# A change to a kernel

A Trainium2 kernel in raw Bass. Each change is traced through the code before it is run; then its result is given, and at the end why.

## The inputs

From the reference program:

~~~python
kernel_name = 'mk_cond_resid_d2_seqx_r2_25264b'
_drawn_inputs = setup_inputs
def setup_inputs(seed: int=0):
    np.random.seed(seed)
    _w = jnp.asarray
    def _rec_inputs():
        import jax
        import jax.numpy as jnp
        _rk = jax.random.key(seed)
        x = -7.109e-05 + 0.9999 * jax.random.normal(jax.random.fold_in(_rk, 1), (32, 512, 512), jnp.float32)
        _lenS = 512 - jax.random.randint(jax.random.fold_in(_rk, 7), (32,), 0, max(1, 512 // 4) + 1, jnp.int32)
        _lenS2 = 512 - jax.random.randint(jax.random.fold_in(_rk, 8), (32,), 0, max(1, 512 // 4) + 1, jnp.int32)
        itok_B_0_8 = jax.random.randint(jax.random.fold_in(_rk, 11), (32,), 0, 9, jnp.int32)
        itok_B_0_30 = jax.random.randint(jax.random.fold_in(_rk, 12), (32,), 0, 31, jnp.int32)
        return (x, itok_B_0_8, itok_B_0_30)
    x, itok_B_0_8, itok_B_0_30 = _rec_inputs()
    def _L0_cond_setup():
        import jax, jax.numpy as jnp
        import numpy as np
        LN_EPS = 1e-05
        key = jax.random.key(seed)
        ks = jax.random.split(key, 8)
        B, S, H, A, L = (32, 1024, 512, 128, 10)
        return {'hidden_states': jax.random.normal(ks[0], (B, S, H), dtype=jnp.float32), 'language_ids': jax.random.randint(ks[1], (B,), 0, L, dtype=jnp.int64), 'W1': jax.random.normal(ks[2], (L, H, A), dtype=jnp.float32) * (1.0 / np.sqrt(H)), 'b1': jnp.zeros((L, A), dtype=jnp.float32), 'W2': jax.random.normal(ks[3], (L, A, H), dtype=jnp.float32) * (1.0 / np.sqrt(A)), 'b2': jnp.zeros((L, H), dtype=jnp.float32), 'gamma': jnp.ones((L, H), dtype=jnp.float32), 'beta': jnp.zeros((L, H), dtype=jnp.float32)}
    _L0_cond_all = _L0_cond_setup()
    _L0_cond_in = {k: v for k, v in _L0_cond_all.items() if k in ('W1', 'b1', 'W2', 'b2', 'gamma', 'beta')}
    del _L0_cond_all
    def _L1_cond_setup():
        import jax, jax.numpy as jnp
        import numpy as np
        C, I, O = (32, 512, 512)
        B, T = (64, 256)
        key = jax.random.key(seed)
        kx, kc, kw, kb = jax.random.split(key, 4)
        x = jax.random.normal(kx, (B, T, I), dtype=jnp.float32)
        cat_ids = jax.random.randint(kc, (B,), 0, C)
        W = 0.02 * jax.random.normal(kw, (C, I, O), dtype=jnp.float32)
        b = jnp.zeros((C, O), dtype=jnp.float32)
        return {'x': x, 'cat_ids': cat_ids, 'W': W, 'b': b}
    _L1_cond_all = _L1_cond_setup()
    _L1_cond_in = {k: v for k, v in _L1_cond_all.items() if k in ('W', 'b')}
    del _L1_cond_all
    return {'x': x, 'itok_B_0_8': itok_B_0_8, 'itok_B_0_30': itok_B_0_30, 'L0_cond_W1': _L0_cond_in['W1'], 'L0_cond_b1': _L0_cond_in['b1'], 'L0_cond_W2': _L0_cond_in['W2'], 'L0_cond_b2': _L0_cond_in['b2'], 'L0_cond_gamma': _L0_cond_in['gamma'], 'L0_cond_beta': _L0_cond_in['beta'], 'L1_cond_W': _L1_cond_in['W'], 'L1_cond_b': _L1_cond_in['b']}
def setup_inputs(seed=0):
    import zlib
    import numpy as np
    out = dict(_drawn_inputs(seed))
    spreads = {'L0_cond_b1': (0.0, 0.1),
     'L0_cond_b2': (0.0, 0.1),
     'L0_cond_gamma': (1.0, 0.2),
     'L0_cond_beta': (0.0, 0.1),
     'L1_cond_b': (0.0, 0.1)}
    factors = {}
    for name, (base, spread) in spreads.items():
        noise = np.random.default_rng([zlib.crc32(name.encode()), seed]).standard_normal(out[name].shape)
        drawn = base * np.exp(spread * noise) if base else spread * noise
        out[name] = jnp.asarray(drawn.astype(out[name].dtype))
    for name, factor in factors.items():
        out[name] = (out[name] * factor).astype(out[name].dtype)
    return out
~~~

## The kernel

This version passes the check below. Parts that the changes do not touch are left out, as marked.

~~~python
import concourse.bass as bass
from concourse import mybir
from contextlib import ExitStack
class Step:
    def __init__(self, h, p):
        self.h, self.p = h, p
    def sample(self, back):
        return 2 * self.h + (self.p - back)
    def pairs(self, back):
        return self.h + (self.p - back) // 2
    def count(self, per, back, more):
        return (2 * per) * self.h + (per * (self.p - back) + more)
    def since(self, k):
        return 2 * self.h + self.p >= k if isinstance(self.h, int) else k <= 2
def adapter_then_conditional_linear(nc, x, lang_ids, cat_ids, W1, b1, W2, b2, gamma, beta, W, b, out):
    F32 = mybir.dt.float32
    F32R = mybir.dt.float32r
    I32 = mybir.dt.int32
    ALU = mybir.AluOpType
    ACT = mybir.ActivationFunctionType
    S, T, H = x.shape
    L, _, A = W1.shape
    G = W.shape[0]
    P = 128
    NT = T // P
    NC = H // P
    NP = 2 * NC + 1
    EPS = 1e-5
    assert A == P and NT == 4 and NC == 4 and S % 2 == 0
    NQ, SQ = 4, 32
    NB = T // SQ
    x_rows = x.rearrange("s (t p) h -> s p t h", p=P)
# ... lines 33 to 36 left out
    def quad(n):
        return slice(n * SQ, (n + 1) * SQ)
    ctx = ExitStack()
    with ctx:
        def sb(name, shape, dt=F32):
            return ctx.enter_context(nc.sbuf_tensor(name, shape, dt))
        def bank(name):
            return ctx.enter_context(nc.psum_tensor(name, [P, 512], F32))
        def sem(name):
            return ctx.enter_context(nc.semaphore(name))
        x_tok = [sb(f"x_tok{i}", [P, NT, H]) for i in range(2)]
        w1_raw = [sb(f"w1_raw{i}", [P, NC, A]) for i in range(2)]
        w2_raw = [sb(f"w2_raw{i}", [P, H]) for i in range(2)]
        w_raw = [sb(f"w_raw{i}", [P, NC, H]) for i in range(2)]
        b2_bc = [sb(f"b2_bc{i}", [P, H]) for i in range(2)]
        b_bc = [sb(f"b_bc{i}", [P, H]) for i in range(2)]
        params = [sb(f"params{i}", [P, NP]) for i in range(2)]
        x_quad = [sb(f"x_quad{i}", [P, NB, NC * SQ]) for i in range(2)]
        xT = [sb(f"xT{i}", [P, NC, T]) for i in range(2)]
        w2_hi = [sb(f"w2_hi{i}", [P, H], F32R) for i in range(2)]
        w2_lo = [sb(f"w2_lo{i}", [P, H], F32R) for i in range(2)]
        hT_hi = sb("hT_hi", [P, T], F32R)
# ... lines 59 to 73 left out
        out_half = [sb(f"out_half{i}", [P, NT // 2, H]) for i in range(2)]
# ... lines 75 to 83 left out
        d_bank = [bank(f"d_bank{i}") for i in range(2)]
        o_bank = [bank(f"o_bank{i}") for i in range(2)]
# ... lines 86 to 88 left out
        def norm_bank(k, c):
            return y_bank[c - 2] if c >= 2 and not k.since(2) else n_bank[c % 2]
        def by_chunk(k):
            return k.since(2) and not (isinstance(k.h, int) and k.h == S // 2)
        def down_bank(t):
            return [d_bank[1], *y_bank, d_bank[0]][t]
        lang_in = sem("lang_in")
        cat_in = sem("cat_in")
        rows_in = sem("rows_in")
        first_x_in = sem("first_x_in")
        first_b1_in = sem("first_b1_in")
        xq_in = [sem(f"xq_in{i}") for i in range(2)]
        x_in = [sem(f"x_in{i}") for i in range(2)]
        w1_in = [sem(f"w1_in{i}") for i in range(2)]
        w2_in = [sem(f"w2_in{i}") for i in range(2)]
        b2_in = [sem(f"b2_in{i}") for i in range(2)]
        params_in = [sem(f"params_in{i}") for i in range(2)]
        w_in = [sem(f"w_in{i}") for i in range(2)]
        b_in = [sem(f"b_in{i}") for i in range(2)]
# ... lines 108 to 111 left out
        down_done = sem("down_done")
# ... lines 113 to 118 left out
        relu_done = sem("relu_done")
# ... lines 120 to 124 left out
        xT_done = sem("xT_done")
        x1_done = sem("x1_done")
# ... lines 127 to 136 left out
        diag_done = sem("diag_done")
        x_b2_done = sem("x_b2_done")
        w_lo_done = sem("w_lo_done")
        OUT_CREDIT = 2
        STORE_CREDIT = 16
        block = ctx.enter_context(nc.Block())
        @block.sync
        def _(sp):
            def sample_id(which, s, count):
                return sp.value_load(ids[0:1, which, bass.ds(s, 1)], min_val=0, max_val=count - 1)
            def load_x_quads(s, p):
                for n in (0, 1):
                    sp.dma_start(x_quad[p][quad(n), :, :],
                                 x_quads[bass.ds(s, 1), n].rearrange("o j b f -> j (o b) f")
                                 ).then_inc(xq_in[p], 16)
            def load_x(s, p):
                sp.dma_start(x_tok[p][:, :, :], x_rows[bass.ds(s, 1)].rearrange("o p t h -> p (o t) h")
                             ).then_inc(x_in[p], 16)
# ... lines 155 to 169 left out
            def load_b(g, p):
                sp.dma_start(b_bc[p][:, :], b[bass.ds(g, 1)].to_broadcast([P, H])).then_inc(b_in[p], 16)
            def store(k, back, half, lo=0, hi=2):
                sp.wait_ge(out_done, k.count(NT, back, 2 * half + hi + OUT_CREDIT))
                dst = out_rows[bass.ds(k.sample(back), 1)].rearrange("o p t h -> p (o t) h")
                sp.dma_start(dst[:, 2 * half + lo:2 * half + hi, :], out_half[half][:, lo:hi, :]
                             ).then_inc(stored[half], 16)
            def step(h, p, loads=True, w_load=True, turn=True, linear=True):
                k, q = Step(h, p), 1 - p
                if loads:
                    lang = sample_id(0, k.sample(-1), L)
                if w_load:
                    cat_w = sample_id(1, k.sample(0), G)
                if turn:
                    cat_b = sample_id(1, k.sample(1), G)
                if loads:
                    sp.wait_ge(xT_done, k.count(NC, 0, 0))
                    load_x_quads(k.sample(-1), q)
                    sp.wait_ge(y_done, k.count(NT, 0, 0))
                    load_w2(lang, q)
                if w_load:
                    if k.since(2):
                        sp.wait_ge(w_lo_done, k.count(NC, 1, 0))
                    load_w(cat_w, p)
                if loads:
# ... lines 195 to 197 left out
                if turn:
                    if k.since(2):
                        sp.wait_ge(out_done, k.count(NT, 2, OUT_CREDIT))
                    load_b(cat_b, q)
                if linear:
                    store(k, 2, 0)
                if loads:
                    sp.wait_ge(x1_lo_done, k.count(NC, 0, 0))
                    load_params(lang, q)
                if linear:
# ... lines 208 to 226 left out
            sp.dma_start(params[0][:, 0:2 * NC],
                         param_table[:, bass.ds(lang0, 1), 0:2 * NC].rearrange("p o n -> p (o n)")
                         ).then_inc(params_in[0], 16)
            load_params(lang1, 1)
            step(0, 1, linear=False)
            with sp.Fori(1, S // 2 - 1) as h:
                step(h, 0)
                step(h, 1)
            step(S // 2 - 1, 0)
            step(S // 2 - 1, 1, loads=False)
            step(S // 2, 0, loads=False, w_load=False)
            last = Step(S // 2, 1)
            store(last, 2, 0)
            store(last, 2, 1, 0, 1)
            store(last, 2, 1, 1, 2)
            sp.wait_ge(stored[0], 16 * S + STORE_CREDIT)
            sp.wait_ge(stored[1], 16 * (S + 1) + STORE_CREDIT)
        @block.gpsimd
        def _(pool):
# ... lines 246 to 250 left out
            def low_w2(p, count):
                pool.wait_ge(w2_hi_done, count)
                pool.tensor_tensor(w2_lo[p][:, :], w2_raw[p][:, :], w2_hi[p][:, :].bitcast(F32),
                                   ALU.subtract).then_inc(w2_lo_done, 1)
            def step(h, p, adapter=True, turn=True, follow=True):
                k, q = Step(h, p), 1 - p
                def plus_identity():
                    pool.wait_ge(w_in[q], 16 * k.pairs(1) + 16)
                    raw = w_raw[q][:, :, :]
                    blocks = bass.AP(raw.tensor, raw.offset, [[NC * H, P], [H + 1, NC], [NC, P]])
# ... lines 261 to 263 left out
                def plus_b2(t):
                    if t == 0:
                        pool.wait_ge(x_in[p], 16 * k.pairs(0) + 16)
                        pool.wait_ge(b2_in[p], 16 * k.pairs(0) + 16)
                        if not k.since(2):
                            pool.wait_ge(first_xT_turned, k.count(NC, 0, NC))
                    pool.tensor_tensor(x_tok[p][:, t, :], x_tok[p][:, t, :], b2_bc[p][:, :],
                                       ALU.add).then_inc(x_b2_done, 1)
                def low_w(c):
                    if c % 2 == 0:
                        pool.wait_ge(w_hi_done, k.count(2, 1, c // 2 + 1))
                    pool.tensor_tensor(w_lo[q][:, c, :], w_raw[q][:, c, :],
                                       w_hi[q][:, c, :].bitcast(F32), ALU.subtract).then_inc(w_lo_done, 1)
# ... lines 277 to 288 left out
                else:
# ... lines 290 to 292 left out
                        plus_b2(0)
                        plus_b2(1)
                    if turn:
                        for c in range(NC):
                            low_w(c)
                    if adapter:
                        plus_b2(2)
                        plus_b2(3)
                if follow:
                    low_w2(q, k.count(1, -1, 1))
            pool.wait_ge(ident_done, 3)
            step(0, 0, turn=False, follow=False)
            step(0, 1)
            with pool.Fori(1, S // 2 - 1) as h:
                step(h, 0)
                step(h, 1)
            step(S // 2 - 1, 0)
            step(S // 2 - 1, 1, follow=False)
            step(S // 2, 0, adapter=False, follow=False)
        @block.scalar
        def _(act):
            def high_w2(p, pairs, k=None):
                act.wait_ge(w2_in[p], 16 * pairs + 16)
                if k is not None and k.since(1):
                    act.wait_ge(down_done, k.count(NT, 0, 0))
                act.activation(w2_hi[p][:, :], w2_raw[p][:, :], ACT.Copy).then_inc(w2_hi_done, 1)
            def high_w2_of_next(k):
                high_w2(1 - k.p, k.pairs(-1), k)
            def normalise(k, t):
                if t == 0:
                    act.wait_ge(rstd_done, k.count(1, 0, 0))
                    if k.since(2):
                        act.wait_ge(nT_done, k.count(NC, 1, 0))
                dst, src = norm[:, t, :], y[:, t, :]
                if by_chunk(k):
                    dst, src = (dst.rearrange("p (c f) -> p c f", c=NC), src.rearrange("p (f c) -> p c f", c=NC))
                act.activation(dst, src, ACT.Identity, scale=rstd[:, t:t + 1],
                               bias=neg_mean_rstd[:, t:t + 1]).then_inc(norm_done, 1)
            def high_w(k, c):
                q = 1 - k.p
                if c == 0:
                    if k.since(2):
                        act.wait_ge(out_done, k.count(NT, 2, OUT_CREDIT))
                    act.wait_ge(diag_done, k.count(1, 0, 0))
                act.activation(w_hi[q][:, c:c + 2, :], w_raw[q][:, c:c + 2, :], ACT.Copy).then_inc(w_hi_done, 1)
            def high_x1(k, c):
                q = 1 - k.p
                if c == 0:
                    act.wait_ge(params_in[q], 16 * k.pairs(1) + 16)
                act.wait_ge(x1_done, k.count(NC, 1, c + 1))
                act.activation(x1T_hi[q][:, c, :], norm_bank(k, c)[:, :], ACT.Identity,
                               bias=params[q][:, NC + c:NC + c + 1]).then_inc(x1_hi_done, 1)
            def relu(k):
                act.wait_ge(up_done, k.count(1, 0, 1))
                if k.since(1):
                    act.wait_ge(params_in[k.p], 16 * k.pairs(0) + 16)
                else:
                    act.wait_ge(first_b1_in, 16)
                act.activation(d_bank[0][:, :], d_bank[0][:, :], ACT.Relu,
                               bias=params[k.p][:, 2 * NC:NP]).then_inc(relu_done, 1)
                act.wait_ge(relu_done, k.count(1, 0, 1))
                act.activation(hT_hi[:, :], d_bank[0][:, :], ACT.Copy).then_inc(h_hi_done, 1)
            def square(k, t):
                act.wait_ge(y_done, k.count(NT, 0, t + 1))
                act.wait_ge(mean_done, k.count(NT, 0, t + 1))
                act.activation(squares[:, t, :], y[:, t, :], ACT.Square, bias=neg_mean[:, t:t + 1],
                               accum_out=sq_sum[:, t:t + 1]).then_inc(sq_done, 1)
            def deviation(k):
                act.wait_ge(sq_done, k.count(NT, 0, NT))
                act.activation(std[:, :], sq_sum[:, :], ACT.Sqrt, scale=1.0 / H,
                               bias=eps[:, 0:1]).then_inc(std_done, 1)
            def step(h, p, adapter=True, follow=True):
                k = Step(h, p)
                high_w(k, 0)
                for t in range(NT):
                    normalise(k, t)
                high_w(k, 2)
                if follow:
                    load_next_x_quads(k)
                if adapter:
                    relu(k)
                high_x1(k, 0)
                high_x1(k, 1)
                if follow:
                    high_w2_of_next(k)
                if adapter:
                    square(k, 0)
                    square(k, 1)
                    square(k, 2)
                high_x1(k, 2)
                high_x1(k, 3)
                if adapter:
                    square(k, 3)
                    deviation(k)
            def load_x_quads(s, p):
                for n in (2, 3):
                    act.dma_start(x_quad[p][quad(n), :, :],
                                  x_quads[bass.ds(s, 1), n].rearrange("o j b f -> j (o b) f")
                                  ).then_inc(xq_in[p], 16)
            def load_next_x_quads(k):
                act.wait_ge(xT_done, k.count(NC, 0, 0))
                load_x_quads(k.sample(-1), 1 - k.p)
            act.dma_start(x_tok[0][:, 2:4, :], x_rows[0, :, 2:4, :]).then_inc(x_in[0], 16)
            act.dma_start(param_rows[:, 0:H], gamma).then_inc(rows_in, 16)
            act.dma_start(param_rows[:, H:2 * H], beta).then_inc(rows_in, 16)
# ... lines 398 to 401 left out
            def copy_first_xT(p, c):
                act.wait_ge(first_xT_turned, NC * p + c + 1)
                act.activation(xT[p][:, c, :], first_xT_bank(c)[:, :], ACT.Copy).then_inc(xT_done, 1)
            for c in range(NC):
                copy_first_xT(0, c)
            high_w2(0, 0)
            relu(k0)
            load_next_x_quads(k1)
            copy_first_xT(1, 0)
            copy_first_xT(1, 1)
            high_w(k1, 0)
# ... lines 413 to 427 left out
            high_x1(k1, 3)
            deviation(k1)
            high_w2_of_next(k1)
            with act.Fori(1, S // 2 - 1) as h:
                step(h, 0)
                step(h, 1)
            step(S // 2 - 1, 0)
            step(S // 2 - 1, 1, follow=False)
            step(S // 2, 0, adapter=False, follow=False)
        @block.vector
        def _(dve):
            STATS = 5
# ... lines 440 to 444 left out
                dve.wait_ge(table_turned, 1)
                dve.tensor_copy(param_table[:, :, :], d_bank[1][:, 0:NP * L].rearrange("p (n l) -> p l n", l=L)
                                ).then_inc(table_done, 1)
            def turn_x(k, c):
                p = k.p % 2
                if c == 0:
                    dve.wait_ge(xq_in[p], 16 * NQ * k.pairs(0))
                dve.transpose(xT[p][:, c, :].rearrange("p (b j) -> p b j", j=SQ),
                              x_quad[p][:, :, c::NC]).then_inc(xT_done, 1)
            def low_h(k):
                dve.wait_ge(h_hi_done, k.count(1, 0, 1))
                dve.tensor_tensor(hT_lo[:, :], d_bank[0][:, :], hT_hi[:, :].bitcast(F32),
                                  ALU.subtract).then_inc(h_lo_done, 1)
            def y_tile(k, t):
                dve.wait_ge(down_done, k.count(NT, 0, t + 1))
                dve.wait_ge(x_b2_done, k.count(NT, 0, t + 1))
                if k.since(1) and not k.since(2):
                    dve.wait_ge(norm_done, t + 1)
                dve.scalar_tensor_tensor(y[:, t, :], down_bank(t)[:, :], 1.0, x_tok[k.p][:, t, :],
                                         ALU.mult, ALU.add, accum_out=y_sum[:, t:t + 1]
                                         ).then_inc(y_done, 1)
            def mean(k, t):
# ... lines 467 to 469 left out
            def y_pair(k, i):
                if i == 0 and k.since(2):
                    dve.wait_ge(norm_done, k.count(NT, 0, 0))
                y_tile(k, 2 * i)
                y_tile(k, 2 * i + 1)
                mean(k, 2 * i)
                mean(k, 2 * i + 1)
            def variance(k):
                dve.tensor_scalar(neg_mean_copy, y_sum[:, :], -1.0 / H, None, ALU.mult).then_inc(stat_done, 1)
                dve.wait_ge(sq_done, k.count(NT, 0, NT))
                dve.tensor_scalar(var_eps, sq_sum[:, :], 1.0 / H, EPS, ALU.mult, ALU.add).then_inc(stat_done, 1)
            def inverse_deviation(k):
                dve.wait_ge(std_done, k.count(1, 0, 1))
                dve.reciprocal(r0[:, :], std[:, :]).then_inc(stat_done, 1)
                dve.wait_ge(stat_done, k.count(STATS, 0, 3))
                dve.scalar_tensor_tensor(newton, r0[:, :], -0.5, var_eps, ALU.mult, ALU.mult).then_inc(stat_done, 1)
                dve.wait_ge(stat_done, k.count(STATS, 0, 4))
                dve.tensor_tensor(newton2, newton, r0[:, :], ALU.mult).then_inc(stat_done, 1)
                dve.wait_ge(stat_done, k.count(STATS, 0, 5))
                dve.scalar_tensor_tensor(rstd[:, :], newton2, 1.5, r0[:, :], ALU.add, ALU.mult
                                         ).then_inc(rstd_only_done, 1)
                dve.wait_ge(rstd_only_done, k.count(1, 0, 1))
                dve.tensor_tensor(neg_mean_rstd[:, :], neg_mean_copy, rstd[:, :], ALU.mult
                                         ).then_inc(rstd_done, 1)
            def x1(k, c):
                q = 1 - k.p
                if c == 0:
                    dve.wait_ge(params_in[q], 16 * k.pairs(1) + 16)
                dve.wait_ge(nT_done, k.count(NC, 1, c + 1))
                dve.scalar_tensor_tensor(norm_bank(k, c)[:, :], norm_bank(k, c)[:, :], params[q][:, c:c + 1],
                                         xT[q][:, c, :], ALU.mult, ALU.add).then_inc(x1_done, 1)
            def low_x1(k, c):
                q = 1 - k.p
                dve.wait_ge(x1_hi_done, k.count(NC, 1, c + 1))
                dve.scalar_tensor_tensor(x1T_lo[q][:, c, :], norm_bank(k, c)[:, :],
                                         params[q][:, NC + c:NC + c + 1], x1T_hi[q][:, c, :].bitcast(F32),
                                         ALU.add, ALU.subtract).then_inc(x1_lo_done, 1)
            def output(k, t):
                dve.wait_ge(linear_done, k.count(NT, 2, t + 1))
                if t == 0:
                    dve.wait_ge(b_in[k.p], 16 * k.pairs(2) + 16)
                if t % 2 == 0:
                    dve.wait_ge(stored[t // 2], k.count(16, 2, STORE_CREDIT))
                dve.tensor_tensor(out_half[t // 2][:, t % 2, :], o_bank[t % 2][:, :], b_bc[k.p][:, :],
                                  ALU.add).then_inc(out_done, 1)
            def step(h, p, adapter=True):
                k = Step(h, p)
                if adapter:
                    turn_x(k, 0)
                    turn_x(k, 1)
                output(k, 0)
                if adapter:
                    turn_x(k, 2)
                    turn_x(k, 3)
                output(k, 1)
                x1(k, 0)
                if adapter:
                    low_h(k)
                x1(k, 1)
                low_x1(k, 0)
                low_x1(k, 1)
                output(k, 2)
                if adapter:
                    y_pair(k, 0)
                    y_pair(k, 1)
                x1(k, 2)
                x1(k, 3)
                low_x1(k, 2)
                low_x1(k, 3)
                output(k, 3)
                if adapter:
                    variance(k)
                    inverse_deviation(k)
# ... lines 543 to 551 left out
            for c in (2, 3):
                dve.wait_ge(first_xT_turned, NC + c + 1)
                dve.tensor_copy(xT[1][:, c, :], first_xT_bank(c)[:, :]).then_inc(xT_done, 1)
            variance(k0)
            inverse_deviation(k0)
            low_h(k1)
            y_pair(k1, 0)
            y_pair(k1, 1)
            x1(k1, 0)
            x1(k1, 1)
# ... lines 562 to 564 left out
            x1(k1, 3)
            low_x1(k1, 2)
            low_x1(k1, 3)
            variance(k1)
            inverse_deviation(k1)
            with dve.Fori(1, S // 2) as h:
                step(h, 0)
                step(h, 1)
            step(S // 2, 0, adapter=False)
            for t in range(NT):
                output(Step(S // 2, 1), t)
        @block.tensor
        def _(pe):
            def split_product(acc, lhs_hi, lhs_lo, rhs_hi, rhs_lo, first, last):
                pe.matmul(acc, lhs_hi, rhs_hi, start=first, stop=False)
                pe.matmul(acc, lhs_hi, rhs_lo, start=False, stop=False)
                return pe.matmul(acc, lhs_lo, rhs_hi, start=False, stop=last)
# ... lines 582 to 584 left out
            def turn_norm(k, c):
                if c == 0:
                    pe.wait_ge(norm_done, k.count(NT, 0, 0))
                if k.since(2):
                    pe.wait_ge(x1_lo_done, k.count(NC, 1, c - 1))
                elif c >= 2:
                    pe.wait_ge(y_done, NT + c)
                for t in range(NT):
                    ins = pe.transpose(norm_bank(k, c)[:, t * P:(t + 1) * P],
                                       norm[:, t, c * P:(c + 1) * P] if by_chunk(k) else norm[:, t, c::NC],
                                       ident[:, :])
                ins.then_inc(nT_done, 1)
            def up(k):
                pe.wait_ge(w1_in[k.p], 16 * k.pairs(0) + 16)
                if k.since(1):
                    pe.wait_ge(y_done, k.count(NT, 0, 0))
                for c in range(NC):
                    pe.wait_ge(xT_done, k.count(NC, 0, c + 1))
                    ins = pe.matmul(d_bank[0][:, :], w1_raw[k.p][:, c, :], xT[k.p][:, c, :],
                                    start=c == 0, stop=c == NC - 1)
                ins.then_inc(up_done, 1)
            def down(k):
                pe.wait_ge(h_lo_done, k.count(1, 0, 1))
                pe.wait_ge(w2_lo_done, k.count(1, 0, 1))
                for t in range(NT):
                    tokens = slice(t * P, (t + 1) * P)
                    split_product(down_bank(t)[:, :], hT_hi[:, tokens], hT_lo[:, tokens],
                                  w2_hi[k.p][:, :], w2_lo[k.p][:, :], True, True).then_inc(down_done, 1)
            def linear_tile(k, t):
                p = k.p
                pe.wait_ge(out_done, k.count(NT, 2, t - 1 + OUT_CREDIT))
                tokens = slice(t * P, (t + 1) * P)
                for c in range(NC):
                    if t == 0:
                        pe.wait_ge(w_lo_done, k.count(NC, 2, c + 1))
                        pe.wait_ge(x1_lo_done, k.count(NC, 2, c + 1))
                    ins = split_product(o_bank[t % 2][:, :], x1T_hi[p][:, c, tokens], x1T_lo[p][:, c, tokens],
                                        w_hi[p][:, c, :], w_lo[p][:, c, :], c == 0, c == NC - 1)
                ins.then_inc(linear_done, 1)
            def step(h, p):
                k = Step(h, p)
                linear_tile(k, 0)
                linear_tile(k, 1)
                up(k)
                turn_norm(k, 0)
                turn_norm(k, 1)
                linear_tile(k, 2)
                down(k)
                turn_norm(k, 2)
                turn_norm(k, 3)
                linear_tile(k, 3)
# ... lines 636 to 674 left out
            for c in range(NC):
                turn_norm(k1, c)
            keep_clock(12, o_bank[1])
            with pe.Fori(1, S // 2) as h:
                step(h, 0)
                step(h, 1)
            k = Step(S // 2, 0)
            linear_tile(k, 0)
            linear_tile(k, 1)
            turn_norm(k, 0)
# ... lines 685 to 687 left out
            turn_norm(k, 3)
            linear_tile(k, 3)
            for t in range(NT):
                linear_tile(Step(S // 2, 1), t)
_INS = ["x", "itok_B_0_8", "itok_B_0_30", "L0_cond_W1", "L0_cond_b1", "L0_cond_W2", "L0_cond_b2",
        "L0_cond_gamma", "L0_cond_beta", "L1_cond_W", "L1_cond_b"]
def kernel(**inputs):
# ... lines 695 to 700 left out
    for name in _INS:
        a = _np.ascontiguousarray(inputs[name])
        arrays[f"in_{name}"] = a
        args.append(nc.dram_tensor(f"in_{name}", a.shape, _mybir.dt.from_np(a.dtype), kind="ExternalInput").ap())
    shape = inputs["x"].shape
    args.append(nc.dram_tensor("out", shape, _mybir.dt.float32, kind="ExternalOutput").ap())
# ... lines 707 to 710 left out
~~~

## The check

Each version is built for the chip and then run in the instruction-level simulator with its race detector on. The run must end, and the outputs must be finite and agree with the reference within bounds. A version can fail by a data race, a semaphore race, a deadlock, NaN or inf, wrong values, a read of memory that it has not written, or a refusal by the build. The simulator fills memory that was never written with NaN and refuses most reads of bytes that still belong to an earlier tile.

## Change 1, to the kernel above

~~~diff
--- before.py
+++ after.py
@@ -1,17 +1,21 @@
 import concourse.bass as bass
 from concourse import mybir
 from contextlib import ExitStack
+ROUND = 6
 class Step:
     def __init__(self, h, p):
         self.h, self.p = h, p
+        self.b, self.x = p % 2, p % 3
     def sample(self, back):
-        return 2 * self.h + (self.p - back)
+        return ROUND * self.h + (self.p - back)
     def pairs(self, back):
-        return self.h + (self.p - back) // 2
+        return ROUND // 2 * self.h + (self.p - back) // 2
     def count(self, per, back, more):
-        return (2 * per) * self.h + (per * (self.p - back) + more)
+        return (ROUND * per) * self.h + (per * (self.p - back) + more)
     def since(self, k):
-        return 2 * self.h + self.p >= k if isinstance(self.h, int) else k <= 2
+        return ROUND * self.h + self.p >= k if isinstance(self.h, int) else k <= 2
+    def last(self, s):
+        return isinstance(self.h, int) and ROUND * self.h + self.p == s
 def adapter_then_conditional_linear(nc, x, lang_ids, cat_ids, W1, b1, W2, b2, gamma, beta, W, b, out):
     F32 = mybir.dt.float32
     F32R = mybir.dt.float32r
@@ -25,8 +29,9 @@
     NT = T // P
     NC = H // P
     NP = 2 * NC + 1
+    NS = 2
     EPS = 1e-5
-    assert A == P and NT == 4 and NC == 4 and S % 2 == 0
+    assert A == P and NT == 4 and NC == 4 and S % ROUND == 2 and S > 2 * ROUND
     NQ, SQ = 4, 32
     NB = T // SQ
     x_rows = x.rearrange("s (t p) h -> s p t h", p=P)
@@ -51,8 +56,12 @@
         b2_bc = [sb(f"b2_bc{i}", [P, H]) for i in range(2)]
         b_bc = [sb(f"b_bc{i}", [P, H]) for i in range(2)]
         params = [sb(f"params{i}", [P, NP]) for i in range(2)]
-        x_quad = [sb(f"x_quad{i}", [P, NB, NC * SQ]) for i in range(2)]
-        xT = [sb(f"xT{i}", [P, NC, T]) for i in range(2)]
+        x_quad = sb("x_quad", [P, NB, NC * SQ])
+        xT = [sb(f"xT{i}", [P, NC, T]) for i in range(3)]
+        xs_hi = sb("xs_hi", [P, NS, T], F32R)
+        xs_lo = sb("xs_lo", [P, NS, T], F32R)
+        w1_hi = sb("w1_hi", [P, NS, A], F32R)
+        w1_lo = sb("w1_lo", [P, NS, A], F32R)
         w2_hi = [sb(f"w2_hi{i}", [P, H], F32R) for i in range(2)]
         w2_lo = [sb(f"w2_lo{i}", [P, H], F32R) for i in range(2)]
         hT_hi = sb("hT_hi", [P, T], F32R)
@@ -89,7 +98,7 @@
         def norm_bank(k, c):
             return y_bank[c - 2] if c >= 2 and not k.since(2) else n_bank[c % 2]
         def by_chunk(k):
-            return k.since(2) and not (isinstance(k.h, int) and k.h == S // 2)
+            return k.since(2) and not k.last(S)
         def down_bank(t):
             return [d_bank[1], *y_bank, d_bank[0]][t]
         lang_in = sem("lang_in")
@@ -97,7 +106,7 @@
         rows_in = sem("rows_in")
         first_x_in = sem("first_x_in")
         first_b1_in = sem("first_b1_in")
-        xq_in = [sem(f"xq_in{i}") for i in range(2)]
+        xq_in = sem("xq_in")
         x_in = [sem(f"x_in{i}") for i in range(2)]
         w1_in = [sem(f"w1_in{i}") for i in range(2)]
         w2_in = [sem(f"w2_in{i}") for i in range(2)]
@@ -137,6 +146,10 @@
         diag_done = sem("diag_done")
         x_b2_done = sem("x_b2_done")
         w_lo_done = sem("w_lo_done")
+        w1_hi_done = sem("w1_hi_done")
+        xs_hi_done = sem("xs_hi_done")
+        w1_lo_done = sem("w1_lo_done")
+        xs_lo_done = sem("xs_lo_done")
         OUT_CREDIT = 2
         STORE_CREDIT = 16
         block = ctx.enter_context(nc.Block())
@@ -144,11 +157,11 @@
         def _(sp):
             def sample_id(which, s, count):
                 return sp.value_load(ids[0:1, which, bass.ds(s, 1)], min_val=0, max_val=count - 1)
-            def load_x_quads(s, p):
+            def load_x_quads(s):
                 for n in (0, 1):
-                    sp.dma_start(x_quad[p][quad(n), :, :],
+                    sp.dma_start(x_quad[quad(n), :, :],
                                  x_quads[bass.ds(s, 1), n].rearrange("o j b f -> j (o b) f")
-                                 ).then_inc(xq_in[p], 16)
+                                 ).then_inc(xq_in, 16)
             def load_x(s, p):
                 sp.dma_start(x_tok[p][:, :, :], x_rows[bass.ds(s, 1)].rearrange("o p t h -> p (o t) h")
                              ).then_inc(x_in[p], 16)
@@ -174,8 +187,9 @@
                 dst = out_rows[bass.ds(k.sample(back), 1)].rearrange("o p t h -> p (o t) h")
                 sp.dma_start(dst[:, 2 * half + lo:2 * half + hi, :], out_half[half][:, lo:hi, :]
                              ).then_inc(stored[half], 16)
-            def step(h, p, loads=True, w_load=True, turn=True, linear=True):
-                k, q = Step(h, p), 1 - p
+            def step(h, p, quads=True, loads=True, w_load=True, turn=True, linear=True):
+                k = Step(h, p)
+                p, q = k.b, 1 - k.b
                 if loads:
                     lang = sample_id(0, k.sample(-1), L)
                 if w_load:
@@ -183,8 +197,6 @@
                 if turn:
                     cat_b = sample_id(1, k.sample(1), G)
                 if loads:
-                    sp.wait_ge(xT_done, k.count(NC, 0, 0))
-                    load_x_quads(k.sample(-1), q)
                     sp.wait_ge(y_done, k.count(NT, 0, 0))
                     load_w2(lang, q)
                 if w_load:
@@ -199,6 +211,9 @@
                     if k.since(2):
                         sp.wait_ge(out_done, k.count(NT, 2, OUT_CREDIT))
                     load_b(cat_b, q)
+                if quads:
+                    sp.wait_ge(xT_done, k.count(NC, 0, 2 * NC))
+                    load_x_quads(k.sample(-2))
                 if linear:
                     store(k, 2, 0)
                 if loads:
@@ -228,14 +243,18 @@
                          param_table[:, bass.ds(lang0, 1), 0:2 * NC].rearrange("p o n -> p (o n)")
                          ).then_inc(params_in[0], 16)
             load_params(lang1, 1)
+            load_x_quads(2)
             step(0, 1, linear=False)
-            with sp.Fori(1, S // 2 - 1) as h:
-                step(h, 0)
-                step(h, 1)
-            step(S // 2 - 1, 0)
-            step(S // 2 - 1, 1, loads=False)
-            step(S // 2, 0, loads=False, w_load=False)
-            last = Step(S // 2, 1)
+            for p in range(2, 2 + ROUND):
+                step(0, p)
+            with sp.Fori(1, S // ROUND - 1) as h:
+                for p in range(2, 2 + ROUND):
+                    step(h, p)
+            for p in range(2, 2 + ROUND):
+                s = S - ROUND + p - 2
+                step(S // ROUND - 1, p, quads=s + 2 < S, loads=s + 1 < S)
+            step(S // ROUND, 2, quads=False, loads=False, w_load=False)
+            last = Step(S // ROUND, 3)
             store(last, 2, 0)
             store(last, 2, 1, 0, 1)
             store(last, 2, 1, 1, 2)
@@ -252,8 +271,18 @@
                 pool.wait_ge(w2_hi_done, count)
                 pool.tensor_tensor(w2_lo[p][:, :], w2_raw[p][:, :], w2_hi[p][:, :].bitcast(F32),
                                    ALU.subtract).then_inc(w2_lo_done, 1)
+            def low_w1(k):
+                pool.wait_ge(w1_hi_done, k.count(1, 0, 0))
+                pool.tensor_tensor(w1_lo[:, :, :], w1_raw[1 - k.b][:, 0:NS, :], w1_hi[:, :, :].bitcast(F32),
+                                   ALU.subtract).then_inc(w1_lo_done, 1)
+            def low_xs(k):
+                pool.wait_ge(xs_hi_done, k.count(1, 0, 0))
+                for c in range(NS):
+                    pool.tensor_tensor(xs_lo[:, c, :], xT[(k.x + 1) % 3][:, c, :], xs_hi[:, c, :].bitcast(F32),
+                                       ALU.subtract).then_inc(xs_lo_done, 1)
             def step(h, p, adapter=True, turn=True, follow=True):
-                k, q = Step(h, p), 1 - p
+                k = Step(h, p)
+                p, q = k.b, 1 - k.b
                 def plus_identity():
                     pool.wait_ge(w_in[q], 16 * k.pairs(1) + 16)
                     raw = w_raw[q][:, :, :]
@@ -293,22 +322,30 @@
                         plus_b2(0)
                         plus_b2(1)
                     if turn:
-                        for c in range(NC):
-                            low_w(c)
+                        low_w(0)
+                        low_w(1)
                     if adapter:
                         plus_b2(2)
                         plus_b2(3)
+                    if turn:
+                        low_w(2)
+                        low_w(3)
                 if follow:
                     low_w2(q, k.count(1, -1, 1))
+                    if k.since(1):
+                        low_w1(k)
+                        low_xs(k)
             pool.wait_ge(ident_done, 3)
             step(0, 0, turn=False, follow=False)
             step(0, 1)
-            with pool.Fori(1, S // 2 - 1) as h:
-                step(h, 0)
-                step(h, 1)
-            step(S // 2 - 1, 0)
-            step(S // 2 - 1, 1, follow=False)
-            step(S // 2, 0, adapter=False, follow=False)
+            for p in range(2, 2 + ROUND):
+                step(0, p)
+            with pool.Fori(1, S // ROUND - 1) as h:
+                for p in range(2, 2 + ROUND):
+                    step(h, p)
+            for p in range(2, 2 + ROUND):
+                step(S // ROUND - 1, p, follow=S - ROUND + p - 1 < S)
+            step(S // ROUND, 2, adapter=False, follow=False)
         @block.scalar
         def _(act):
             def high_w2(p, pairs, k=None):
@@ -317,7 +354,7 @@
                     act.wait_ge(down_done, k.count(NT, 0, 0))
                 act.activation(w2_hi[p][:, :], w2_raw[p][:, :], ACT.Copy).then_inc(w2_hi_done, 1)
             def high_w2_of_next(k):
-                high_w2(1 - k.p, k.pairs(-1), k)
+                high_w2(1 - k.b, k.pairs(-1), k)
             def normalise(k, t):
                 if t == 0:
                     act.wait_ge(rstd_done, k.count(1, 0, 0))
@@ -329,14 +366,14 @@
                 act.activation(dst, src, ACT.Identity, scale=rstd[:, t:t + 1],
                                bias=neg_mean_rstd[:, t:t + 1]).then_inc(norm_done, 1)
             def high_w(k, c):
-                q = 1 - k.p
+                q = 1 - k.b
                 if c == 0:
                     if k.since(2):
                         act.wait_ge(out_done, k.count(NT, 2, OUT_CREDIT))
                     act.wait_ge(diag_done, k.count(1, 0, 0))
                 act.activation(w_hi[q][:, c:c + 2, :], w_raw[q][:, c:c + 2, :], ACT.Copy).then_inc(w_hi_done, 1)
             def high_x1(k, c):
-                q = 1 - k.p
+                q = 1 - k.b
                 if c == 0:
                     act.wait_ge(params_in[q], 16 * k.pairs(1) + 16)
                 act.wait_ge(x1_done, k.count(NC, 1, c + 1))
@@ -345,11 +382,11 @@
             def relu(k):
                 act.wait_ge(up_done, k.count(1, 0, 1))
                 if k.since(1):
-                    act.wait_ge(params_in[k.p], 16 * k.pairs(0) + 16)
+                    act.wait_ge(params_in[k.b], 16 * k.pairs(0) + 16)
                 else:
                     act.wait_ge(first_b1_in, 16)
                 act.activation(d_bank[0][:, :], d_bank[0][:, :], ACT.Relu,
-                               bias=params[k.p][:, 2 * NC:NP]).then_inc(relu_done, 1)
+                               bias=params[k.b][:, 2 * NC:NP]).then_inc(relu_done, 1)
                 act.wait_ge(relu_done, k.count(1, 0, 1))
                 act.activation(hT_hi[:, :], d_bank[0][:, :], ACT.Copy).then_inc(h_hi_done, 1)
             def square(k, t):
@@ -361,20 +398,27 @@
                 act.wait_ge(sq_done, k.count(NT, 0, NT))
                 act.activation(std[:, :], sq_sum[:, :], ACT.Sqrt, scale=1.0 / H,
                                bias=eps[:, 0:1]).then_inc(std_done, 1)
+            def high_w1_of_next(k):
+                act.wait_ge(w1_in[1 - k.b], 16 * k.pairs(-1) + 16)
+                act.activation(w1_hi[:, :, :], w1_raw[1 - k.b][:, 0:NS, :], ACT.Copy).then_inc(w1_hi_done, 1)
+            def high_xs_of_next(k):
+                act.wait_ge(xT_done, k.count(NC, 0, NC + NS))
+                act.activation(xs_hi[:, :, :], xT[(k.x + 1) % 3][:, 0:NS, :], ACT.Copy).then_inc(xs_hi_done, 1)
             def step(h, p, adapter=True, follow=True):
                 k = Step(h, p)
                 high_w(k, 0)
                 for t in range(NT):
                     normalise(k, t)
                 high_w(k, 2)
-                if follow:
-                    load_next_x_quads(k)
                 if adapter:
                     relu(k)
+                if follow and not k.last(S - 2):
+                    load_next_x_quads(k)
                 high_x1(k, 0)
                 high_x1(k, 1)
                 if follow:
                     high_w2_of_next(k)
+                    high_w1_of_next(k)
                 if adapter:
                     square(k, 0)
                     square(k, 1)
@@ -384,14 +428,16 @@
                 if adapter:
                     square(k, 3)
                     deviation(k)
-            def load_x_quads(s, p):
+                if follow:
+                    high_xs_of_next(k)
+            def load_x_quads(s):
                 for n in (2, 3):
-                    act.dma_start(x_quad[p][quad(n), :, :],
+                    act.dma_start(x_quad[quad(n), :, :],
                                   x_quads[bass.ds(s, 1), n].rearrange("o j b f -> j (o b) f")
-                                  ).then_inc(xq_in[p], 16)
+                                  ).then_inc(xq_in, 16)
             def load_next_x_quads(k):
-                act.wait_ge(xT_done, k.count(NC, 0, 0))
-                load_x_quads(k.sample(-1), 1 - k.p)
+                act.wait_ge(xT_done, k.count(NC, 0, 2 * NC))
+                load_x_quads(k.sample(-2))
             act.dma_start(x_tok[0][:, 2:4, :], x_rows[0, :, 2:4, :]).then_inc(x_in[0], 16)
             act.dma_start(param_rows[:, 0:H], gamma).then_inc(rows_in, 16)
             act.dma_start(param_rows[:, H:2 * H], beta).then_inc(rows_in, 16)
@@ -406,7 +452,7 @@
                 copy_first_xT(0, c)
             high_w2(0, 0)
             relu(k0)
-            load_next_x_quads(k1)
+            load_x_quads(2)
             copy_first_xT(1, 0)
             copy_first_xT(1, 1)
             high_w(k1, 0)
@@ -428,12 +474,17 @@
             high_x1(k1, 3)
             deviation(k1)
             high_w2_of_next(k1)
-            with act.Fori(1, S // 2 - 1) as h:
-                step(h, 0)
-                step(h, 1)
-            step(S // 2 - 1, 0)
-            step(S // 2 - 1, 1, follow=False)
-            step(S // 2, 0, adapter=False, follow=False)
+            load_next_x_quads(k1)
+            high_w1_of_next(k1)
+            high_xs_of_next(k1)
+            for p in range(2, 2 + ROUND):
+                step(0, p)
+            with act.Fori(1, S // ROUND - 1) as h:
+                for p in range(2, 2 + ROUND):
+                    step(h, p)
+            for p in range(2, 2 + ROUND):
+                step(S // ROUND - 1, p, follow=S - ROUND + p - 1 < S)
+            step(S // ROUND, 2, adapter=False, follow=False)
         @block.vector
         def _(dve):
             STATS = 5
@@ -445,12 +496,11 @@
                 dve.wait_ge(table_turned, 1)
                 dve.tensor_copy(param_table[:, :, :], d_bank[1][:, 0:NP * L].rearrange("p (n l) -> p l n", l=L)
                                 ).then_inc(table_done, 1)
-            def turn_x(k, c):
-                p = k.p % 2
+            def turn_next_x(k, c):
                 if c == 0:
-                    dve.wait_ge(xq_in[p], 16 * NQ * k.pairs(0))
-                dve.transpose(xT[p][:, c, :].rearrange("p (b j) -> p b j", j=SQ),
-                              x_quad[p][:, :, c::NC]).then_inc(xT_done, 1)
+                    dve.wait_ge(xq_in, k.count(16 * NQ, 0, 0))
+                dve.transpose(xT[(k.x + 1) % 3][:, c, :].rearrange("p (b j) -> p b j", j=SQ),
+                              x_quad[:, :, c::NC]).then_inc(xT_done, 1)
             def low_h(k):
                 dve.wait_ge(h_hi_done, k.count(1, 0, 1))
                 dve.tensor_tensor(hT_lo[:, :], d_bank[0][:, :], hT_hi[:, :].bitcast(F32),
@@ -460,7 +510,7 @@
                 dve.wait_ge(x_b2_done, k.count(NT, 0, t + 1))
                 if k.since(1) and not k.since(2):
                     dve.wait_ge(norm_done, t + 1)
-                dve.scalar_tensor_tensor(y[:, t, :], down_bank(t)[:, :], 1.0, x_tok[k.p][:, t, :],
+                dve.scalar_tensor_tensor(y[:, t, :], down_bank(t)[:, :], 1.0, x_tok[k.b][:, t, :],
                                          ALU.mult, ALU.add, accum_out=y_sum[:, t:t + 1]
                                          ).then_inc(y_done, 1)
             def mean(k, t):
@@ -492,14 +542,14 @@
                 dve.tensor_tensor(neg_mean_rstd[:, :], neg_mean_copy, rstd[:, :], ALU.mult
                                          ).then_inc(rstd_done, 1)
             def x1(k, c):
-                q = 1 - k.p
+                q = 1 - k.b
                 if c == 0:
                     dve.wait_ge(params_in[q], 16 * k.pairs(1) + 16)
                 dve.wait_ge(nT_done, k.count(NC, 1, c + 1))
                 dve.scalar_tensor_tensor(norm_bank(k, c)[:, :], norm_bank(k, c)[:, :], params[q][:, c:c + 1],
-                                         xT[q][:, c, :], ALU.mult, ALU.add).then_inc(x1_done, 1)
+                                         xT[(k.x + 2) % 3][:, c, :], ALU.mult, ALU.add).then_inc(x1_done, 1)
             def low_x1(k, c):
-                q = 1 - k.p
+                q = 1 - k.b
                 dve.wait_ge(x1_hi_done, k.count(NC, 1, c + 1))
                 dve.scalar_tensor_tensor(x1T_lo[q][:, c, :], norm_bank(k, c)[:, :],
                                          params[q][:, NC + c:NC + c + 1], x1T_hi[q][:, c, :].bitcast(F32),
@@ -507,20 +557,20 @@
             def output(k, t):
                 dve.wait_ge(linear_done, k.count(NT, 2, t + 1))
                 if t == 0:
-                    dve.wait_ge(b_in[k.p], 16 * k.pairs(2) + 16)
+                    dve.wait_ge(b_in[k.b], 16 * k.pairs(2) + 16)
                 if t % 2 == 0:
                     dve.wait_ge(stored[t // 2], k.count(16, 2, STORE_CREDIT))
-                dve.tensor_tensor(out_half[t // 2][:, t % 2, :], o_bank[t % 2][:, :], b_bc[k.p][:, :],
+                dve.tensor_tensor(out_half[t // 2][:, t % 2, :], o_bank[t % 2][:, :], b_bc[k.b][:, :],
                                   ALU.add).then_inc(out_done, 1)
-            def step(h, p, adapter=True):
+            def step(h, p, adapter=True, follow=True):
                 k = Step(h, p)
-                if adapter:
-                    turn_x(k, 0)
-                    turn_x(k, 1)
+                if follow:
+                    turn_next_x(k, 0)
+                    turn_next_x(k, 1)
                 output(k, 0)
-                if adapter:
-                    turn_x(k, 2)
-                    turn_x(k, 3)
+                if follow:
+                    turn_next_x(k, 2)
+                    turn_next_x(k, 3)
                 output(k, 1)
                 x1(k, 0)
                 if adapter:
@@ -555,6 +605,7 @@
             variance(k0)
             inverse_deviation(k0)
             low_h(k1)
+            turn_next_x(k1, 0)
             y_pair(k1, 0)
             y_pair(k1, 1)
             x1(k1, 0)
@@ -565,14 +616,21 @@
             x1(k1, 3)
             low_x1(k1, 2)
             low_x1(k1, 3)
+            turn_next_x(k1, 1)
             variance(k1)
             inverse_deviation(k1)
-            with dve.Fori(1, S // 2) as h:
-                step(h, 0)
-                step(h, 1)
-            step(S // 2, 0, adapter=False)
+            turn_next_x(k1, 2)
+            turn_next_x(k1, 3)
+            for p in range(2, 2 + ROUND):
+                step(0, p)
+            with dve.Fori(1, S // ROUND - 1) as h:
+                for p in range(2, 2 + ROUND):
+                    step(h, p)
+            for p in range(2, 2 + ROUND):
+                step(S // ROUND - 1, p, follow=S - ROUND + p - 1 < S)
+            step(S // ROUND, 2, adapter=False, follow=False)
             for t in range(NT):
-                output(Step(S // 2, 1), t)
+                output(Step(S // ROUND, 3), t)
         @block.tensor
         def _(pe):
             def split_product(acc, lhs_hi, lhs_lo, rhs_hi, rhs_lo, first, last):
@@ -595,13 +653,19 @@
                                        ident[:, :])
                 ins.then_inc(nT_done, 1)
             def up(k):
-                pe.wait_ge(w1_in[k.p], 16 * k.pairs(0) + 16)
+                acc, parts = d_bank[0][:, :], NS if k.since(2) else 0
+                pe.wait_ge(w1_in[k.b], 16 * k.pairs(0) + 16)
                 if k.since(1):
                     pe.wait_ge(y_done, k.count(NT, 0, 0))
-                for c in range(NC):
+                for c in range(parts, NC):
                     pe.wait_ge(xT_done, k.count(NC, 0, c + 1))
-                    ins = pe.matmul(d_bank[0][:, :], w1_raw[k.p][:, c, :], xT[k.p][:, c, :],
-                                    start=c == 0, stop=c == NC - 1)
+                    ins = pe.matmul(acc, w1_raw[k.b][:, c, :], xT[k.x][:, c, :], start=c == parts, stop=c == NC - 1 and not parts)
+                if parts:
+                    pe.wait_ge(w1_lo_done, k.count(1, 2, 1))
+                for c in range(parts):
+                    pe.wait_ge(xs_lo_done, k.count(NS, 2, c + 1))
+                    ins = split_product(acc, w1_hi[:, c, :], w1_lo[:, c, :], xs_hi[:, c, :], xs_lo[:, c, :],
+                                        False, c == parts - 1)
                 ins.then_inc(up_done, 1)
             def down(k):
                 pe.wait_ge(h_lo_done, k.count(1, 0, 1))
@@ -609,9 +673,9 @@
                 for t in range(NT):
                     tokens = slice(t * P, (t + 1) * P)
                     split_product(down_bank(t)[:, :], hT_hi[:, tokens], hT_lo[:, tokens],
-                                  w2_hi[k.p][:, :], w2_lo[k.p][:, :], True, True).then_inc(down_done, 1)
+                                  w2_hi[k.b][:, :], w2_lo[k.b][:, :], True, True).then_inc(down_done, 1)
             def linear_tile(k, t):
-                p = k.p
+                p = k.b
                 pe.wait_ge(out_done, k.count(NT, 2, t - 1 + OUT_CREDIT))
                 tokens = slice(t * P, (t + 1) * P)
                 for c in range(NC):
@@ -675,10 +739,12 @@
             for c in range(NC):
                 turn_norm(k1, c)
             keep_clock(12, o_bank[1])
-            with pe.Fori(1, S // 2) as h:
-                step(h, 0)
-                step(h, 1)
-            k = Step(S // 2, 0)
+            for p in range(2, 2 + ROUND):
+                step(0, p)
+            with pe.Fori(1, S // ROUND) as h:
+                for p in range(2, 2 + ROUND):
+                    step(h, p)
+            k = Step(S // ROUND, 2)
             linear_tile(k, 0)
             linear_tile(k, 1)
             turn_norm(k, 0)
@@ -688,7 +754,7 @@
             turn_norm(k, 3)
             linear_tile(k, 3)
             for t in range(NT):
-                linear_tile(Step(S // 2, 1), t)
+                linear_tile(Step(S // ROUND, 3), t)
 _INS = ["x", "itok_B_0_8", "itok_B_0_30", "L0_cond_W1", "L0_cond_b1", "L0_cond_W2", "L0_cond_b2",
         "L0_cond_gamma", "L0_cond_beta", "L1_cond_W", "L1_cond_b"]
 def kernel(**inputs):
~~~

### Trace

1. The hunks in order.
- `Step`: `ROUND = 6`, `b = p % 2`, `x = p % 3`; `sample`, `pairs`, `count`, `since` rescaled, `last` added.
- Buffers: `x_quad` goes from two to one, `xT` from two to three; new `xs_hi`, `xs_lo`, `w1_hi`, `w1_lo` in F32R. `by_chunk` uses `last(S)`.
- Semaphores: `xq_in` becomes one; four new ones.
- SP: x quads loaded two samples ahead, later in the step, with a `quads` flag; loops unrolled by six.
- Pool: `low_w1` and `low_xs` added; `low_w(2)`, `low_w(3)` moved behind `plus_b2(3)`.
- ACT: quad load moved behind `relu`; `high_w1_of_next` and `high_xs_of_next` added.
- DVE: `turn_next_x` turns sample s+1 in step s; `x1` reads `xT[(k.x + 2) % 3]`.
- PE: `up` takes chunks 2, 3 plainly and 0, 1 as split products from step 2.

2. Indices. S = 32: 32 % 6 = 2 and 32 > 12, so the assert holds. Steps run 0 and 1 in the prologue, 2..7 with h = 0, 8..25 in `Fori(1, 4)`, 26..31 with h = 4, then `Step(5, 2)` = 32 and `Step(5, 3)` = 33. PE and its `Fori(1, 5)` cover 8..31. Six is divisible by 2 and 3, so `b` and `x` equal sample mod 2 and mod 3. `pairs` gives 3h + (p - back)//2, for sample 31 12 + 3 = 15, as before. `last` is false for a loop variable, and `by_chunk` agrees between ACT and PE at step 32.

3. Can `xq_in` be met by the wrong load? Sample 2 is loaded first: two DMAs on SP and two on ACT, 64 in all. `dve.wait_ge(xq_in, k.count(16 * NQ, 0, 0))` at s = 1 asks for 64 and turns sample 2. Sample 3 is issued by both queues after `wait_ge(xT_done, k.count(NC, 0, 2 * NC))` = 12, when all chunks of samples 0, 1, 2 are in xT. At s = 10 the turn asks for 640 = ten loads (samples 2..11). At s = 30 it asks for 1920 = samples 2..31. No two loads are in flight together, so partial counts cannot mix: the Trainium skill's DMA page warns of exactly that for two DMAs sharing a semaphore, but here each threshold is the sum of all outstanding DMAs. The same xT_done wait orders overwriting `x_quad` after its last read.

4. Do SP and ACT load the same samples at the end? SP: `quads=s + 2 < S`, true for 26..29. ACT: `follow and not k.last(S - 2)`, follow for 26..30 without 30, again 26..29. DVE turns for 26..30. The sets match.

5. Is an xT slot overwritten early? Step s writes slot (s+1) mod 3, formerly sample s-2. Its last reader is `x1` in DVE step s-1, whose completion is forced by `low_x1`'s wait on x1_hi_done, which follows x1_done. `up(s-2)` finished before `low_h(s-2)` on DVE, and ACT and Pool reads of sample s-2 precede its `up`. At step 32 `x1` reads (2 + 2) % 3 = 1, and sample 31 is in 7 % 3 = 1. In the prologue sample 2 goes into the unused `xT[2]`.

6. xT_done has two incrementing engines in the prologue. `turn_next_x(k1, 0)` stands after `low_h(k1)`, which needs `relu(k1)` and so `up(k1)`; that required xT_done = 8. Every first copy is complete by then, and later increments are DVE only.

7. Split operands, first trip. ACT's prologue writes w1_hi (1) and xs_hi (1). Pool's step 1 waits `w1_hi_done` >= 1 and `xs_hi_done` >= 1, then makes w1_lo_done = 1 and xs_lo_done = 2. `up` at step 2 waits count(1, 2, 1) = 1 and count(2, 2, c+1) = 1, 2. At step 10: 9, then 17 and 18, made by Pool step 9. At 31: 30 and 60. Pool step 0 has `follow=False`. All four tensors are written before the first read.

8. Could ACT overwrite w1_hi or xs_hi while PE reads them? In step s both writers follow `relu(k)`, which waits `up_done` for s. The low halves follow the high halves by semaphore, and `up(s)` waited for the previous low halves, so Pool's reads are also past. w1_raw's reload is in a line not printed; SP's printed `y_done` wait before `load_w2` covers `y(s-1)`, hence `up(s-1)` and its split producers.

9. The accumulation. For c = 2 `start=c == parts` is true; c = 3 has stop false; the split products have start false, and the last stops at c = 1. One `start` clears the bank's bits and the rest add. d_bank[0] was freed by `y_done`. k0 and k1 keep the old four-chunk form because `since(2)` is false. Operands are F32R on both sides in the split part, fp32 on both sides in the plain part; Pool and ACT touch only SBUF in the additions.

10. Is there a wait cycle? Pool step s ends after `xs_hi_done`, at the end of ACT step s. ACT there needs `xT_done` 4s+6, `x1_done` and `y_done`. `y_done` needs `plus_b2(2)` and (3), which precede Pool's late waits. Only then do Pool's `plus_identity(s+1)` and ACT's `high_w(s+1)` go on: forward order. The moved `low_w(2)` feeds `linear_tile` in step s+1 only. ACT's quad wait 4s+8 needs `turn_next_x(s, 3)`, behind `output(s, 0)`, which needs `linear_tile(s, 0)`; its w_lo count 4(s-2)+4 comes from Pool step s-1. SP issues load_b before the quad wait, so the `b_in` wait in `output` of the next step is not held by it.

11. Prologue cycle? SP step 1 and ACT both wait xT_done = 12, reached after `inverse_deviation(k1)`. That needs std_done from ACT's `deviation(k1)`, issued before ACT's wait. `high_w1_of_next(k1)` waits w1_in[0] = 32, whose load sits in lines 195 to 197 or later, not printed. Lines 195 to 197 are an `if loads:` body ahead of the quad wait, with room for it; the place is not guessed further.

12. Space. One x_quad less (8 KiB) and one xT more (8 KiB) cancel; xs halves add 8 KiB and w1 halves 2 KiB. Net 10 KiB per partition. Hidden allocations keep the total from being formed. Semaphores grow by three.

13. SP now unrolls some twenty steps with up to three `value_load` results each, where it had about seven. Whether registers are released is not shown, and the Trainium skill does not say; this is a residual build risk.

14. Weighing. No printed line gives an unordered access or a cycle. The riskiest new access is reuse of the single `x_quad`, closed by `wait_ge(xT_done, k.count(NC, 0, 2 * NC))` on both queues; next is the overwrite of w1_hi and xs_hi, closed by `relu`'s `up_done` wait. The residual doubts are SBUF space and SP registers. The forecast is a pass.

Verdict before the run: it passes the check (chance of passing: 82 in 100).

### Result

The version passed the check.

## Why change 1 passed

A near version failed with a data race:

~~~text
RaceCondition: Single-core race (core 0)
READ(w1_raw0) without proper synchronization with prior op WRITE(w1_raw0) that updates w1_in0 to 32, but this READ only waited on w1_in0 >= 16. The prior op is SDMA packets on HWDGE queue of SP (qSPDynamicHW) engines 0,1,2,3,4,5,6,7,8,9,10,11,12,13,14,15 (#20 on engine 0).
Prior Instruction I-178 :  SP DMACopy out=[dt.float32@w1_raw0_set:[[512, 128], [1, 512]], R64[SP_bcreg0_lo:SP_bcreg0_hi]] in=[dt.float32@in_L0_cond_W1_set:R[SP_tmp_164][[512, 128], [1, 512]], R64[SP_bcreg0_lo:SP_bcreg0_hi]] queue=qSPDynamicHW mode=Copy oob_is_err=True cce_op=AluOpType.bypass single_packet=False ant_dge_precooked=True  update:S[w1_in0]+=16
[cut]
~~~

From that version to this one:

~~~diff
--- before.py
+++ after.py
@@ -273,9 +273,9 @@
                                    ALU.subtract).then_inc(w2_lo_done, 1)
             def low_w1(k):
-                pool.wait_ge(w1_hi_done, k.count(1, 1, 0))
+                pool.wait_ge(w1_hi_done, k.count(1, 0, 0))
                 pool.tensor_tensor(w1_lo[:, :, :], w1_raw[1 - k.b][:, 0:NS, :], w1_hi[:, :, :].bitcast(F32),
                                    ALU.subtract).then_inc(w1_lo_done, 1)
             def low_xs(k):
-                pool.wait_ge(xs_hi_done, k.count(1, 1, 0))
+                pool.wait_ge(xs_hi_done, k.count(1, 0, 0))
                 for c in range(NS):
                     pool.tensor_tensor(xs_lo[:, c, :], xT[(k.x + 1) % 3][:, c, :], xs_hi[:, c, :].bitcast(F32),
~~~

`low_w1` and `low_xs` are new Pool reads that have no wait of their own on the data's arrival. No printed Pool line waits on `w1_in`. The DMA into `w1_raw` reaches Pool only through ACT: `high_w1_of_next` waits `w1_in[1 - k.b]` at `16 * k.pairs(-1) + 16` and then increments `w1_hi_done`.

At step 1, `pairs(-1)` is 1, so ACT waits 32. Pool's `k.count(1, 0, 0)` is 1, ACT's first increment. That one wait orders the load, the write of `w1_hi` and the Pool subtraction. In step s the threshold is s, exactly the increment made for sample s+1.

The near version had `k.count(1, 1, 0)`, which is s - 1 and so 0 at step 1: no wait. `low_w1` then reads `w1_raw[0]` while the second load may be in flight. The message says just this: the write takes `w1_in0` to 32, the read had waited only for 16. Its printed part does not name the reader. PE's `up` of sample 2 and ACT's `high_w1_of_next` wait for 32 themselves, which leaves Pool's `low_w1` in step 1, and the repair changes only Pool's waits. The same slip in `low_xs` left `xs_hi` unordered; the printed part of the message does not report that pair.

The rule comes from the code's counts and the message. The overwrite side holds too: ACT's next writes follow `up_done`, and `up` waited for both low halves.

On a chip. No chip run of this version is shown, and a pass in the simulator leaves that open.

The trace in hindsight. The forecast was right. Step 7 decided it: it ran `w1_hi_done` and `xs_hi_done` at 1 in step 1, and these are the waits that the near version weakened. It did not spell out that `w1_hi_done` is also Pool's only order against the `w1_raw` load.

Two steps are wrong in a detail. Step 10, "feeds `linear_tile` in step s+1 only": SP's `sp.wait_ge(w_lo_done, k.count(NC, 1, 0))` before `load_w` in step s+1 asks for 4s, so it waits for the moved `low_w(2)` and `low_w(3)` too; that is still forward order. Step 13, "where it had about seven": the old SP program had six step bodies (1 + 2 + 2 + 1); the new one has 20 (1 + 6 + 6 + 6 + 1).

Step 11 rested on the unprinted load of w1; the pass settles that it arrives without a cycle, and the near message shows an SP copy taking `w1_in0` to 32. The pass also settles the space doubt of step 12 and the register doubt of step 13 for this build.

To carry over. When an added instruction on one engine reads DMA-filled memory and waits only on another engine's semaphore, work out that count at the first trip: one lower can mean no wait at all and loses the DMA's order too.
